# Transformer layer with causal biased attention, gated LoRA feed-forward and Strassen-style products

A Trainium2 kernel in raw Bass, and a series of changes to it. Each change is traced through the code, then its result is given.

The kernel normalises the tokens of two batch pairs and multiplies them by seven weight matrices, each in seven Strassen-style steps on operands split into high and low `F32R` parts. Step n uses four PSUM banks, 0 to 3 or 4 to 7 by parity, and the scalar and vector engines drain them, raising `s_drain_a` or `s_drain_v`. Projection results go to DRAM and come back as `q`, `k` and `v` for 128 attention units, grouped in 32 sets of four heads. For each unit the tensor engine issues scores, transposes and the value product, while output-projection parts of earlier sets go through the two `fill` banks and are added into `acc`. All ordering between engines and DMA queues is by explicit counting semaphores.

## The inputs

The reference program's inputs, by name, type and shape:

~~~text
L0_attn_hidden_states: float32 [4, 512, 1024]
L0_attn_w_qkv: float32 [1024, 6144]
L0_attn_w_o: float32 [4096, 1024]
L0_ffn_W: float32 [1024, 1024]
L0_ffn_b: float32 [1024]
L0_ffn_A: float32 [64, 1024]
L0_ffn_B: float32 [1024, 64]
L0_ffn_gate_w: float32 [4, 1024]
L0_ffn_gate_b: float32 [4]
~~~

## The kernel

This version passes the check below. Parts that the changes do not touch are left out, as marked.

~~~python
from contextlib import ExitStack
import numpy as np
import concourse.bass as bass
from concourse import mybir
ALU = mybir.AluOpType
ACT = mybir.ActivationFunctionType
AX = mybir.AxisListType
F32 = mybir.dt.float32
F32R = mybir.dt.float32r
P = 128
HIDDEN = 1024
HEADS = 32
KV_HEADS = 8
G = HEADS // KV_HEADS
D = 128
BATCH = 4
SEQ = 512
TOKENS = BATCH * SEQ
SCALE = float(D) ** -0.5
EPS = 1e-5
RANKS = (8, 16, 32, 64)
R = max(RANKS)
E = len(RANKS)
MASKED = 1e36
AG = R + E
LK = R + 1
PAIRS = BATCH // 2
TT = 8
KT = 4
QT = SEQ // P
NP = QT * (QT + 1) // 2 * P
OFF = [P * (i * (i + 1) // 2) for i in range(QT)]
TOFF = {0: 0, 1: 512, 3: 896, 2: 1024}
MATRICES = 7
VALUES, KEYS, FFN, Q0, Q1, Q2, Q3 = range(MATRICES)
QUERIES = {Q0: 0, Q1: 1, Q2: 2, Q3: 3}
STEPS = 7
STARTS = (0, 1, 3)
LAST = Q3
TOTAL = PAIRS * MATRICES * STEPS
UNITS = BATCH * HEADS
SETS = UNITS // G
PARTS = 2 * STEPS
SHARES = (range(0, 4), range(4, 7), range(7, 11), range(11, 14))
OUT_SUMS = ((0, 3), (0, 2), (0, 6), (0, 4), (1, 3), (1, 2), (1, 6), (1, 4))
SUM_SHARES = (range(0, 3), range(3, 4), range(4, 7), range(7, 8))
GROUPS = KV_HEADS
GROUP_UNITS = SETS // GROUPS * G
WO_SUMS = (4, 2, 3, 5)
WO_SUMS_IN = {7: (4,), 8: (2, 3), 9: (5,)}
WO_ORDER = (0, 1, 3, 2, 4, 5, 6)
HIGHS_FIRST = {10: (4, 5)}
HIGHS_LAST = {8: (0, 1), 9: (3, 2), 10: (6,)}
LOWS_EARLY = {10: (2,)}
LOWS_MIDDLE = {9: (0, 1), 10: (4,)}
LOWS_LAST = {9: (3,), 10: (5, 6)}
def block_program(nc, x, w_all, w_o, w_ag, w_lora, gate_b, consts, out):
    with ExitStack() as ctx:
        base = 16512
        def at(name, offset, shape, dt=F32):
            return nc.alloc_sbuf_tensor_at(name, shape, dt, offset=base + offset)
        def sem(name):
            return ctx.enter_context(nc.semaphore(name))
        K = 1024
        x_hi = at("x_hi", 0, [P, STEPS, KT, SEQ], F32R)
        x_lo = at("x_lo", 56 * K, [P, STEPS, KT, SEQ], F32R)
        x_raw = at("x_raw", 56 * K, [P, STEPS, KT, SEQ])
# ... lines 68 to 112 left out
        pt_lo = at("pt_lo", 71 * K, [P, NP], F32R)
        wo = at("wo", 76 * K, [P, STEPS, 2, 1024], F32R)
        op_hi = at("op_hi", 132 * K, [P, PARTS, 2, P], F32R)
        op_lo = at("op_lo", 146 * K, [P, PARTS, 2, P], F32R)
        op_raw = at("op_raw", 146 * K, [P, PARTS, 2, P])
        wo_sum = at("wo_sum", 76 * K, [P, STEPS, 2, 1024])
        acc = at("acc", 172 * K, [P, TT, HIDDEN])
        qk_s = nc.dram_tensor("qk_s", (BATCH, HEADS + KV_HEADS, P, 2, SEQ), F32).ap()
        v_s = nc.dram_tensor("v_s", (BATCH, KV_HEADS, P, 2, QT, D), F32).ap()
        acc_s = nc.dram_tensor("acc_s", (TOKENS, HIDDEN), F32).ap()
        lora_s = nc.dram_tensor("lora_s", (2, LK, HIDDEN), F32).ap()
        banks = [ctx.enter_context(nc.psum_tensor(f"ps{i}", [P, 512], F32)) for i in range(8)]
        ps_c, ps_b, ps_a, ps_t0, ps_t1, ps_o = banks[0:6]
        fill = banks[6:8]
        score_bank = {3: ps_c[:, :], 2: ps_b[:, 0:3 * P], 0: ps_a[:, 0:P], 1: ps_a[:, P:3 * P]}
        t_banks = [(ps_t0, 0, 512), (ps_t1, 512, 512), (ps_o, 1024, 256)]
        s_ident = sem("s_ident")
        s_const = sem("s_const")
        s_rows = [sem(f"s_rows{i}") for i in range(TT)]
        s_raw = [sem(f"s_raw{i}") for i in range(4)]
        s_link = sem("s_link")
        s_var = sem("s_var")
        s_std = sem("s_std")
        s_rstd = sem("s_rstd")
        s_xn = sem("s_xn")
        s_xt = sem("s_xt")
        s_x0_hi = sem("s_x0_hi")
        s_x0_lo = sem("s_x0_lo")
# ... lines 141 to 178 left out
        s_u_hi = sem("s_u_hi")
        s_u_lo = sem("s_u_lo")
        s_q = [sem(f"s_q{i}") for i in range(2)]
        s_k = [sem(f"s_k{i}") for i in range(2)]
        s_v = [sem(f"s_v{i}") for i in range(2)]
        s_wo_raw = [sem(f"s_wo_raw{i}") for i in range(4)]
        s_wo_sum = sem("s_wo_sum")
        s_wo_hi = sem("s_wo_hi")
        s_wo_lo = sem("s_wo_lo")
        s_bias = sem("s_bias")
        s_scores = sem("s_scores")
        s_neg_max = sem("s_neg_max")
        s_exp = sem("s_exp")
        s_inv = sem("s_inv")
        s_probs = sem("s_probs")
        s_pt = sem("s_pt")
        s_pt_hi = sem("s_pt_hi")
        s_pt_lo = sem("s_pt_lo")
        s_o = sem("s_o")
# ... lines 198 to 204 left out
        s_out = [sem(f"s_out{i}") for i in range(TT)]
        def number(pr, m, st):
            return (pr * MATRICES + m) * STEPS + st
        def place(n):
            return n // (MATRICES * STEPS), n // STEPS % MATRICES, n % STEPS
        def bank_of(n, s):
            return banks[4 * (n % 2) + s]
        def by_act(n):
            _, m, st = place(n)
            return m != FFN and st in (0, 2, 3)
        def drained(n, s):
            before = sum(by_act(i) == by_act(n) for i in range(n))
            return (s_drain_a if by_act(n) else s_drain_v), 4 * before + s + 1
        def split(n, half):
            return 2 * n + half + 1
        def sums(pr, m):
            return 4 * (pr * MATRICES + m)
        def plain(pr, m):
            return pr * (MATRICES - 1) + m - (m > FFN)
        def stored_h(pr, m, i):
            return 16 * (4 * plain(pr, m) + i)
        def stored(pr, m, i):
            return 16 * (2 * (pr * MATRICES + m) + i)
        def stores_h(pr, m, i):
            return stored_h(pr, m, i) + 16 * 3 * (4 * pr + (min(i, 4) if m == VALUES else 4))
        def stores_r(pr, m, i):
            return stored(pr, m, i) + 16 * 3 * (2 * pr + (min(i, 2) if m == VALUES else 2))
        WEIGHT = (0, 1, 0, 3, 2, 1, 3)
        SUM = {2: 3, 3: 1, 4: 2, 5: 4}
        def loaded(pr, m, st):
            g = pr * MATRICES + m
            return 16 * ((2 * g + 2) if st == 6 else (2 * g + 1) if WEIGHT[st] == 3 else g + 1)
        def turned(pr, t):
            return [bank_of(number(pr, VALUES, 0 if t == 0 else 1), c) for c in range(4)]
        def in_tiles(bank):
            return bank[:, :].rearrange("p (k c) -> p k c", k=KT)
        def unit(n):
            return n // (2 * G) % PAIRS, n // GROUP_UNITS, n // G % 2, n % G
        def fills(n):
            s, c = (n - 2) // G - 1, (n - 2) % G
            if s < 0 or s >= SETS:
                return []
            return [(s, part // STEPS, part % STEPS) for part in SHARES[c]]
        def shaped(n):
            s, c = (n - 1) // G - 1, (n - 1) % G
            if not 0 <= s < SETS:
                return s, [], []
            return s, [OUT_SUMS[i] for i in SUM_SHARES[c]], list(SHARES[c])
        def at_blocks(s, tile):
            one, two = at_raw[s % 2]
            first, second = slice(tile * P, (tile + 1) * P), slice((tile + 2) * P, (tile + 3) * P)
            return one[:, :, first], two[:, :, first], one[:, :, second], two[:, :, second]
        def op_source(s, part):
            tile, k = part // STEPS, part % STEPS
            b11, b21, _, b22 = at_blocks(s, tile)
            return {0: b11, 1: b21, 5: b22}.get(k, op_raw[:, part])
        def making(n, table):
            group, place_ = (n + G) // GROUP_UNITS, (n + G) % GROUP_UNITS
            return [(group, i) for i in table.get(place_, ())] if group < GROUPS else []
        def summed(group, step):
            return len(WO_SUMS) * group + WO_SUMS.index(step) + 1
        def made(group, step):
            return STEPS * group + WO_ORDER.index(step) + 1
        def used(group, step):
            return PARTS * (SETS // GROUPS * group - 1) + STEPS + step + 1
        def wo_source(step):
            return {0: wo_raw[0][:, :], 1: wo_raw[1][:, :], 6: wo_raw[3][:, :], 4: wo_raw[2][:, :],
                    5: wo_raw[1][:, :]}.get(step, wo_sum[:, step, 1])
        block = ctx.enter_context(nc.Block())
        @block.sync
        def _(sp):
            sp.dma_start(ident[:, :], consts[:, SEQ:SEQ + P]).then_inc(s_ident, 16)
            def tokens(pr, t):
                if pr:
                    sp.wait_ge(s_bank, 4 * (number(pr - 1, LAST, t + 2) + 1))
                for j in range(2):
                    sp.dma_start(rows[:, 2 * t + j, :],
                                 x[bass.ds((pr * 2 + j) * SEQ + t * P, P), :]).then_inc(s_rows[2 * t + j], 16)
            def weights(pr, m, i, st):
                if st is not None:
                    sp.wait_ge(s_w_lo, split(number(pr, m, 0) + st, 1))
                sp.dma_start(raw[i][:, :], w_all[m, i]).then_inc(s_raw[i], 16)
            tokens(0, 0)
# ... lines 288 to 293 left out
            for pr in range(PAIRS):
                for m in range(MATRICES):
# ... lines 296 to 299 left out
                    if follow is not None:
                        sp.wait_ge(s_sum, sums(pr, m) + 4)
                        sp.wait_ge(s_w_lo, split(number(pr, m, 2), 1))
                        sp.dma_start(raw[0][:, :], w_all[follow, 0]).then_inc(s_raw[0], 16)
                    sp.wait_ge(s_w_lo, split(number(pr, m, 3), 1))
                    sp.dma_start(raw[3][:, :], w_all[m, 3]).then_inc(s_raw[3], 16)
                    if m == LAST and follow is not None:
                        tokens(pr + 1, 0)
                    if follow is not None:
                        sp.wait_ge(s_w_lo, split(number(pr, m, 4), 1))
                        sp.dma_start(raw[2][:, :], w_all[follow, 2]).then_inc(s_raw[2], 16)
                        if m == LAST:
                            tokens(pr + 1, 1)
                        sp.wait_ge(s_w_lo, split(number(pr, m, 5), 1))
                        sp.dma_start(raw[1][:, :], w_all[follow, 1]).then_inc(s_raw[1], 16)
                        if m == LAST:
                            tokens(pr + 1, 2)
                        sp.wait_ge(s_w_lo, split(number(pr, m, 6), 1))
                        sp.dma_start(raw[3][:, :], w_all[follow, 3]).then_inc(s_raw[3], 16)
                        if m == LAST:
                            tokens(pr + 1, 3)
            def out_block(group, i):
                half, pair = i // 2, i % 2
                head = group * G + 2 * pair
                sp.dma_start(wo_raw[i][:, :].rearrange("p (h c) -> p h c", h=2),
                             w_o[bass.ds(head * P, 2 * P), half * 512:(half + 1) * 512].rearrange("(h p) c -> p h c", p=P)
                             ).then_inc(s_wo_raw[i], 16)
            def out_weights(n):
                if n in (1, 2):
                    sp.wait_ge(s_bank, 4 * TOTAL)
                    for i in ((0, 2), (1, 3))[n - 1]:
                        out_block(0, i)
                group = n // GROUP_UNITS
                if n % GROUP_UNITS == 2 * G + 2 and group + 1 < GROUPS:
                    sp.wait_ge(s_wo_lo, STEPS * (group + 1))
                    sp.wait_ge(s_wo_sum, len(WO_SUMS) * (group + 1))
                    for i in range(4):
                        out_block(group + 1, i)
            def sums_home(pr, b, t):
                return bass.ds((pr * TT + b * QT + t) * P, P)
            def take_in(s, tile):
                pr, _, b, _ = unit(s * G)
                for t in (tile, tile + 2):
                    if s >= 2:
                        sp.wait_ge(s_out[b * QT + t], 16 * (s // 2))
                    sp.dma_start(acc[:, b * QT + t, :], acc_s[sums_home(pr, b, t), :]).then_inc(s_acc_in[b * QT + t], 16)
            def put_out(s, tile):
                pr, g, b, _ = unit(s * G)
                sp.wait_ge(s_acc, PARTS * s + STEPS * (tile + 1))
                for t in (tile, tile + 2):
                    to = out if g == GROUPS - 1 else acc_s
                    sp.dma_start(to[sums_home(pr, b, t), :], acc[:, b * QT + t, :]).then_inc(s_out[b * QT + t], 16)
            def sums_in_and_out(n):
                if n == 3:
                    sp.wait_ge(s_store_h, stores_h(2, VALUES, 0))
                    sp.wait_ge(s_store_a, stores_r(2, VALUES, 0))
                    sp.wait_ge(s_store_b, stores_r(2, VALUES, 0))
                if n in range(3, 7):
                    take_in((n - 3) // 2, (n - 3) % 2)
                for s in range(SETS):
                    since = n - G * s - 10
                    if since in (0, 2):
                        put_out(s, since // 2)
                    if since in (1, 3) and s + 2 < SETS:
                        take_in(s + 2, since // 2)
            sp.wait_ge(s_bank, 4 * (number(PAIRS - 1, LAST, 2) + 1))
            for n in range(UNITS):
                pr, g, b, h = unit(n)
                s = n // G
                if n == 0:
                    sp.wait_ge(s_store_h, stores_h(1, VALUES, 0))
                    sp.wait_ge(s_store_a, stores_r(1, VALUES, 0))
                    sp.wait_ge(s_store_b, stores_r(1, VALUES, 0))
                if n >= 2:
                    sp.wait_ge(s_scores, 3 * (n - 1))
                if h == 0:
                    sp.dma_start(k[:, s % 2].bitcast(F32), qk_s[pr * 2 + b, HEADS + g]).then_inc(s_k[s % 2], 16)
                sp.dma_start(q[:, n % 2].bitcast(F32), qk_s[pr * 2 + b, g * G + h]).then_inc(s_q[n % 2], 16)
                if h == 0:
                    if n >= 2 * G:
                        sp.wait_ge(s_o, n - G)
                    sp.dma_start(v[:, s % 2].bitcast(F32),
                                 v_s[pr * 2 + b, g].rearrange("p l t d -> p l (t d)")).then_inc(s_v[s % 2], 16)
                out_weights(n)
                sums_in_and_out(n)
            for n in range(UNITS, UNITS + 3 * G):
                sums_in_and_out(n)
            for tt in range(TT):
                sp.wait_ge(s_out[tt], 16 * SETS // 2)
        @block.gpsimd
        def _(pool):
            pool.dma_start(gbias[:, :], gate_b.partition_broadcast(P)).then_inc(s_const, 16)
            pool.dma_start(slopes[:, :], consts[:, SEQ + P:SEQ + P + HEADS]).then_inc(s_const, 16)
            pool.dma_start(lora_raw[0:LK, :], w_lora).then_inc(s_lora_raw, 16)
            def differences(pr, t):
                i, mine = pr * QT + t, slice(t * P, (t + 1) * P)
                t3, t2, t4 = x_raw[:, 4, :, mine], x_raw[:, 2, :, mine], x_raw[:, 6, :, mine]
                b21, t1, b22 = x_raw[:, 1, :, mine], x_raw[:, 3, :, mine], x_raw[:, 5, :, mine]
# ... lines 398 to 401 left out
                if pr and t == 0:
                    pool.wait_ge(s_bank, 4 * number(pr, VALUES, 0))
                pool.wait_ge(s_x_raw, 3 * i + 3)
                pool.wait_ge(s_t, 3 * i + 2)
                nc.gpsimd.tensor_tensor(t4, b21, t2, ALU.subtract).then_inc(s_t, 1)
            differences(0, 0)
            def store(m, pr, i, j, level, source, signal):
                b = pr * 2 + j
                if m == VALUES:
                    for t in range(QT):
                        pool.dma_start(v_s[b, 4 * i:4 * i + 4, :, level, t, :].rearrange("g p d -> p g d"),
                                       source[:, t, :].rearrange("p (g d) -> p g d", g=4)).then_inc(signal, 16)
                    return
                first = (HEADS if m == KEYS else 8 * QUERIES[m]) + 4 * i
                pool.dma_start(qk_s[b, first:first + 4, :, level, :].rearrange("h p c -> p h c"),
                               source).then_inc(signal, 16)
            def block_of(dram, pr, i, j):
                b = pr * 2 + j
                return dram[bass.ds(b * SEQ, SEQ), i * 512:(i + 1) * 512].rearrange("(t p) c -> p t c", p=P)
            for pr in range(PAIRS):
                for m in range(MATRICES):
# ... lines 423 to 431 left out
                    if m == FFN:
# ... lines 433 to 440 left out
                        pool.dma_start(res_b[:, :, :], block_of(x, pr, 0, 1)).then_inc(s_before_b, 16)
                        pool.wait_ge(s_drain_v, drained(number(pr, m, 1), 3)[1])
                        pool.dma_start(block_of(acc_s, pr, 0, 0), res_a[:, :, :]).then_inc(s_store_a, 16)
                        pool.wait_ge(s_store_a, stores_r(pr, m, 1))
                        pool.dma_start(res_a[:, :, :], block_of(x, pr, 1, 1)).then_inc(s_before_a, 16)
                        pool.wait_ge(s_drain_v, drained(number(pr, m, 4), 3)[1])
                        pool.dma_start(block_of(acc_s, pr, 1, 1), res_a[:, :, :]).then_inc(s_store_a, 16)
                        pool.wait_ge(s_drain_v, drained(number(pr, m, 5), 3)[1])
                        pool.dma_start(block_of(acc_s, pr, 0, 1), res_b[:, :, :]).then_inc(s_store_b, 16)
                        pool.wait_ge(s_store_b, stores_r(pr, m, 1))
                        pool.dma_start(res_b[:, :, :], block_of(x, pr, 1, 0)).then_inc(s_before_b, 16)
                        pool.wait_ge(s_drain_v, drained(number(pr, m, 6), 3)[1])
                        pool.dma_start(block_of(acc_s, pr, 1, 0), res_b[:, :, :]).then_inc(s_store_b, 16)
                        continue
                    for c, (i, j, res, signal) in enumerate(((0, 0, res_a, s_store_a), (1, 1, res_a, s_store_a),
                                                             (0, 1, res_b, s_store_b))):
                        pool.wait_ge(s_res_hi, lo + c + 1)
                        store(m, pr, i, j, 0, res_hi[:, :, :].bitcast(F32), s_store_h)
                        pool.wait_ge(s_res_lo, lo + c + 1)
                        store(m, pr, i, j, 1, res[:, :, :], signal)
                    if m == LAST and pr == PAIRS - 1:
                        pool.wait_ge(s_bank, 4 * (number(pr, m, 4) + 1))
                        pool.dma_start(dist[:, :], consts[:, 0:SEQ]).then_inc(s_const, 16)
                    pool.wait_ge(s_last_hi, 4 * (plain(pr, m) + 1))
                    store(m, pr, 1, 0, 0, res_hi[:, :, :].bitcast(F32), s_store_h)
                    pool.wait_ge(s_drain_v, drained(number(pr, m, 6), 3)[1])
                    store(m, pr, 1, 0, 1, res_b[:, :, :], s_store_b)
                    if m == LAST and pr + 1 < PAIRS:
                        differences(pr + 1, 0)
            def out_sum(s, tile, k):
                b11, b21, b12, b22 = at_blocks(s, tile)
                to = op_raw[:, tile * STEPS + k]
# ... lines 473 to 485 left out
            def wo_sums(group, step):
# ... lines 487 to 497 left out
                elif step in (2, 3):
                    pool.wait_ge(s_bank, 4 * TOTAL)
                if step != 4:
                    pool.wait_ge(s_wo_sum, summed(group, 4 if step == 2 else 2))
                if step == 5:
                    pool.wait_ge(s_wo_lo, made(group, 1))
# ... lines 504 to 518 left out
        def _(pe):
            def product(to, st, mv, start, stop):
                (st_hi, st_lo), (mv_hi, mv_lo) = st, mv
                pe.matmul(to, st_hi, mv_hi, start=start, stop=False, skip_group_check=True)
                pe.matmul(to, st_hi, mv_lo, start=False, stop=False, skip_group_check=True)
                return pe.matmul(to, st_lo, mv_hi, start=False, stop=stop, skip_group_check=True)
# ... lines 525 to 534 left out
            def free(n, s):
                if n >= 2:
                    pe.wait_ge(*drained(n - 2, s))
            def weights_ready(n, half):
                pe.wait_ge(s_w_lo, split(n, half))
            def lora(to, s, half, operands):
                mine, cols = slice(s * P, (s + 1) * P), slice(half * 512, (half + 1) * 512)
                u_h, u_l = operands
                return product(to[:, :], (u_h[0:LK, mine], u_l[0:LK, mine]),
                               (lora_hi[0:LK, cols], lora_lo[0:LK, cols]), False, True)
            first_batch, second_batch = [(u_hi[:, j * SEQ:(j + 1) * SEQ], u_lo[:, j * SEQ:(j + 1) * SEQ]) for j in range(2)]
            LORA = {1: (0, first_batch), 4: (1, second_batch), 5: (0, second_batch), 6: (1, (d_hi, d_lo))}
            def step(pr, m, st):
                n = number(pr, m, st)
                extra = LORA.get(st) if m == FFN else None
                if m == VALUES and st == 1:
                    pe.wait_ge(s_x0_lo, QT * (pr + 1))
                    pe.wait_ge(s_x_raw, 3 * QT * (pr + 1))
                for kt in range(KT):
                    if kt % 2 == 0:
                        weights_ready(n, kt // 2)
                        if m == VALUES and st >= 2:
                            pe.wait_ge(s_x_lo, 10 * pr + 2 * (st - 2) + kt // 2 + 1)
                    if kt == 2:
                        between(pr, m, st)
                    for s in range(4):
                        if kt == 0:
                            free(n, s)
                            if m == VALUES and st == 1:
                                pe.wait_ge(s_x1_lo, QT * pr + s + 1)
                        last = product(bank_of(n, s)[:, :], *operand(n, kt, s),
                                       kt == 0 and st in STARTS, kt == KT - 1 and extra is None)
                        if kt == KT - 1 and extra is not None:
                            if st == 1 and s == 0:
                                pe.wait_ge(s_u_lo, 3 * (pr + 1))
                                pe.wait_ge(s_lora_in, 32 * (pr + 1))
                            last = lora(bank_of(n, s), s, *extra)
                        if kt == 1 and s == 3:
                            last.then_inc(s_first, 1)
                        if kt == KT - 1:
                            last.then_inc(s_bank, 1)
            def turn(pr, t):
                for c, bank in enumerate(turned(pr, t)):
# ... lines 578 to 580 left out
                    if t == 0 and pr:
                        pe.wait_ge(*drained(number(pr, VALUES, 0) - 2, c))
                    if t == 1 and pr:
                        pe.wait_ge(*drained(number(pr, VALUES, 0) - 1, c))
                    if t >= 2:
                        pe.wait_ge(s_x0_lo, pr * QT + t)
# ... lines 587 to 592 left out
            def first_tile(pr, t):
# ... lines 594 to 598 left out
                for kt in range(KT):
# ... lines 600 to 602 left out
                    if t == 3 and kt == 1:
                        last.then_inc(s_first, 1)
                last.then_inc(s_bank, 1)
            def first_step(pr):
                turn(pr, 1)
# ... lines 608 to 613 left out
            def between(pr, m, st):
                n = number(pr, m, st)
                one, two, three = (bank_of(n + 1, s) for s in range(3))
                if m == VALUES and st == 6:
                    pe.wait_ge(*drained(n - 1, 0))
                    pe.wait_ge(*drained(n - 1, 1))
                    pe.wait_ge(s_ag_lo, pr + 1)
                    for to, parts in ((one, ((0, 0), (1, 1))), (two, ((0, 3), (0, 0), (1, 5)))):
# ... lines 622 to 629 left out
                if m == KEYS and st == 2:
                    pe.wait_ge(*drained(n - 1, 0))
                    pe.wait_ge(*drained(n - 1, 1))
                    pe.wait_ge(s_ag_row, 2 * pr + 2)
                    for half, to in enumerate((one, two)):
# ... lines 635 to 639 left out
                if m == KEYS and st == 6:
                    for s in range(3):
                        pe.wait_ge(*drained(n - 1, s))
                    pe.wait_ge(s_u, pr + 1)
                    for half, to in enumerate((one, two)):
# ... lines 645 to 649 left out
                if m == LAST and st == 6:
                    if pr + 1 < PAIRS:
                        turn(pr + 1, 0)
                    else:
                        for s in range(3):
                            pe.wait_ge(*drained(n - 1, s))
                        scores(0)
            def after_between(pr, m, st):
                if m == KEYS and st == 0:
                    pe.wait_ge(s_ag_row, 2 * pr + 2)
                if m == KEYS and st == 3:
                    pe.wait_ge(s_ag_out, 2 * (pr + 1))
                if m == KEYS + 1 and st == 0:
                    pe.wait_ge(s_u_lo, 3 * (pr + 1))
            def scores(n):
                s = n // G
                if n % G == 0:
                    pe.wait_ge(s_k[s % 2], 16 * (s // 2 + 1))
                pe.wait_ge(s_q[n % 2], 16 * (n // 2 + 1))
                for c, i in enumerate((3, 2, 0, 1)):
                    if n and i != 1:
                        pe.wait_ge(s_neg_max, QT * (n - 1) + (c + 1 if i else 4))
                    cut, keys = slice(i * P, (i + 1) * P), slice(0, (i + 1) * P)
                    last = product(score_bank[i], (q[:, n % 2, 0, cut], q[:, n % 2, 1, cut]),
                                   (k[:, s % 2, 0, keys], k[:, s % 2, 1, keys]), True, True)
                    if i != 0:
                        last.then_inc(s_scores, 1)
            def transposes(n):
                pe.wait_ge(s_probs, n + 1)
                for (to, _, _), blocks in zip(t_banks, (
                        [(0, i) for i in range(4)], [(1, 1), (1, 2), (1, 3), (3, 3)], [(2, 2), (2, 3)])):
                    if to is ps_o and n:
                        pe.wait_ge(s_at_raw, n)
                    for c, (j, i) in enumerate(blocks):
                        last = pe.transpose(to[:, c * P:(c + 1) * P],
                                            probs[:, n % 2, OFF[i] + j * P:OFF[i] + (j + 1) * P], ident[:, :])
                    last.then_inc(s_pt, 1)
# ... lines 687 to 697 left out
            def fill_in(s, tile, k):
                part = tile * STEPS + k
                f = PARTS * s + part
                if s % (SETS // GROUPS) == 0 and tile == 0:
                    pe.wait_ge(s_wo_lo, made(s // (SETS // GROUPS), k))
                pe.wait_ge(s_op_lo, f + 1)
                if f >= 2:
                    pe.wait_ge(s_acc, f - 1)
                for kt in range(2):
                    cols = slice(kt * 512, (kt + 1) * 512)
                    last = product(fill[f % 2][:, :], (op_hi[:, part, kt, :], op_lo[:, part, kt, :]),
                                   (wo[:, k, 0, cols], wo[:, k, 1, cols]), kt == 0 and k in STARTS, kt == 1)
                last.then_inc(s_fill, 1)
            pe.wait_ge(s_ident, 16)
            turn(0, 0)
            for pr in range(PAIRS):
                first_step(pr)
                for m in range(MATRICES):
                    for st in range(1 if m == VALUES else 0, STEPS):
                        after_between(pr, m, st)
                        step(pr, m, st)
            for n in (TOTAL - 2, TOTAL - 1):
                for s in range(4):
                    pe.wait_ge(*drained(n, s))
            for n in range(UNITS + G + 2):
                if 1 <= n < UNITS:
                    scores(n)
                todo = fills(n)
                for f in todo[:1]:
                    fill_in(*f)
                if 1 <= n <= UNITS:
                    transposes(n - 1)
                for f in todo[1:3]:
                    fill_in(*f)
                if 1 <= n <= UNITS:
                    attend(n - 1)
                for f in todo[3:]:
                    fill_in(*f)
        @block.scalar
        def _(act):
            def high(to, source, signal):
                nc.scalar.activation(to, source, ACT.Copy).then_inc(signal, 1)
            def weights(n, half):
# ... lines 741 to 744 left out
                if before >= 0:
                    if before % 2:
                        act.wait_ge(s_bank, 4 * (before // 2 + 1))
                    else:
                        act.wait_ge(s_first, before // 2 + 1)
# ... lines 750 to 755 left out
            def deviation(pr, t):
                act.wait_ge(s_var, pr * QT + t + 1)
                two = slice(2 * t, 2 * t + 2)
                nc.scalar.activation(root[:, two], root[:, two], ACT.Sqrt).then_inc(s_std, 1)
# ... lines 760 to 773 left out
            def second_tile(pr, t):
                i, mine = pr * QT + t, slice(t * P, (t + 1) * P)
                act.wait_ge(s_x_raw, 3 * i + 3)
                high(x_hi[:, 1, :, mine], x_raw[:, 1, :, mine], s_x1_hi)
# ... lines 778 to 785 left out
            def later_operand(pr, m, st, half):
                if m != VALUES or st not in range(1, STEPS - 1):
                    return
                act.wait_ge(s_t, 3 * QT * (pr + 1))
                high(x_hi[:, st + 1, 2 * half:2 * half + 2, :], x_raw[:, st + 1, 2 * half:2 * half + 2, :], s_x_hi)
            def leave(n):
# ... lines 792 to 794 left out
                if st in (0, 2, 3):
# ... lines 796 to 798 left out
                    else:
                        act.wait_ge(s_store_a, stores_r(pr, m, 0 if st == 0 else 1))
                    for s in range(4):
                        act.wait_ge(s_bank, 4 * n + s + 1)
                        high(res[:, s, :], bank_of(n, s)[:, :], s_drain_a)
                    return
                i = {1: 0, 4: 1, 5: 2, 6: 3}[st]
                if st == 6:
                    act.wait_ge(s_store_h, stores_h(pr, m, 3))
                    act.wait_ge(s_res_lo, 3 * plain(pr, m) + 3)
                    for s in range(4):
                        act.wait_ge(s_bank, 4 * n + s + 1)
                        high(res_hi[:, s, :], bank_of(n, s)[:, :], s_last_hi)
                    return
# ... lines 813 to 815 left out
                if m == VALUES and st == 1 and pr == 0:
                    act.wait_ge(s_lora_s, 32)
                act.wait_ge(*drained(n, 3))
                high(res_hi[:, :, :], (res_b if st == 5 else res_a)[:, :, :], s_res_hi)
            def gate_parts(pr, m, st):
# ... lines 821 to 850 left out
            def transposed(n):
                for i, (ps, to, width) in enumerate(t_banks):
                    act.wait_ge(s_pt, 3 * n + i + 1)
                    high(pt_hi[:, to:to + width], ps[:, 0:width], s_pt_hi)
# ... lines 855 to 881 left out
            def out_split(group, step):
                if group:
                    act.wait_ge(s_fill, used(group, step))
                else:
                    act.wait_ge(s_bank, 4 * TOTAL)
                if step in WO_SUMS:
                    act.wait_ge(s_wo_sum, summed(group, step))
# ... lines 889 to 936 left out
        def _(dve):
            links = [0]
            def link(ins):
                links[0] += 1
                ins.then_inc(s_link, 1)
                dve.wait_ge(s_link, links[0])
            def low(to, source, high, signal):
                nc.vector.tensor_tensor(to, source, high.bitcast(F32), ALU.subtract).then_inc(signal, 1)
# ... lines 945 to 950 left out
            def deviation(pr, t):
                for j in range(2):
                    dve.wait_ge(s_rows[2 * t + j], 16 * (pr + 1))
                    for half in range(2):
                        last = nc.vector.bn_stats(stats[:, j, half, :],
                                                  rows[:, 2 * t + j, half * 512:(half + 1) * 512])
                link(last)
                for j in range(2):
                    last = nc.vector.bn_aggr(moments[:, 2 * t + j, :], stats[:, j])
                link(last)
                two = slice(2 * t, 2 * t + 2)
                nc.vector.tensor_scalar(root[:, two], moments[:, two, 1], EPS, None, ALU.add).then_inc(s_var, 1)
            def reciprocals(pr, t):
                i = pr * QT + t
                two = slice(2 * t, 2 * t + 2)
                mean, variance = moments[:, two, 0], moments[:, two, 1]
                dve.wait_ge(s_std, i + 1)
                link(nc.vector.reciprocal(rstd[:, two], root[:, two]))
                link(nc.vector.scalar_tensor_tensor(newton[:, two], variance, EPS, rstd[:, two], ALU.add, ALU.mult))
                link(nc.vector.scalar_tensor_tensor(newton[:, two], newton[:, two], -0.5, rstd[:, two], ALU.mult, ALU.mult))
                link(nc.vector.scalar_tensor_tensor(rstd[:, two], newton[:, two], 1.5, rstd[:, two], ALU.add, ALU.mult))
                nc.vector.scalar_tensor_tensor(shift[:, two], mean, -1.0, rstd[:, two], ALU.mult,
                                               ALU.mult).then_inc(s_rstd, 1)
# ... lines 974 to 980 left out
            def second_tile(pr, t):
                i, mine = pr * QT + t, slice(t * P, (t + 1) * P)
                dve.wait_ge(s_x1_hi, i + 1)
                dve.wait_ge(s_t, 3 * i + 3)
                low(x_lo[:, 1, :, mine], x_raw[:, 1, :, mine], x_hi[:, 1, :, mine], s_x1_lo)
# ... lines 986 to 999 left out
            def weight_sums(pr, m, st):
                a11, a12, a21, a22 = (r[:, :] for r in raw)
                g = pr * MATRICES + m
                if st == 0:
# ... lines 1004 to 1007 left out
                    nc.vector.tensor_tensor(a21, a11, a21, ALU.subtract).then_inc(s_sum, 1)
                    dve.wait_ge(s_w_lo, split(number(pr, m, 0), 1))
                    dve.wait_ge(s_sum, sums(pr, m) + 2)
                    nc.vector.tensor_tensor(a11, a22, a11, ALU.subtract).then_inc(s_sum, 1)
                if st == 1:
                    dve.wait_ge(s_w_lo, split(number(pr, m, 1), 1))
                    dve.wait_ge(s_sum, sums(pr, m) + 3)
                    nc.vector.tensor_tensor(a12, a12, a11, ALU.subtract).then_inc(s_sum, 1)
            def add(res, n, s):
                dve.wait_ge(s_bank, 4 * n + s + 1)
                nc.vector.tensor_tensor(res[:, s, :], bank_of(n, s)[:, :], res[:, s, :], ALU.add).then_inc(s_drain_v, 1)
            def leave(n):
                pr, m, st = place(n)
                if m == FFN:
# ... lines 1022 to 1026 left out
                    if st in (1, 4, 5):
                        dve.wait_ge(s_drain_v, drained({1: n - 1, 4: n - 1, 5: n - 3}[st], 3)[1])
                    for s in range(4):
                        add(res, n, s)
                    return
                if st in (1, 4, 5):
                    res = res_b if st == 5 else res_a
                    for s in range(4):
                        dve.wait_ge(*drained({1: n - 1, 4: n - 1, 5: n - 3}[st], s))
                        add(res, n, s)
                if st == 6:
# ... lines 1038 to 1067 left out
            def gate_parts(pr, m, st):
# ... lines 1069 to 1074 left out
                if m == KEYS and st == 3:
                    dve.wait_ge(s_const, 32)
                    dve.wait_ge(s_ag_out, 2 * (pr + 1))
                    gate_scores()
# ... lines 1079 to 1087 left out
            def ahead(pr, m, st):
# ... lines 1089 to 1091 left out
                        reciprocals(pr + 1, 0)
                    if st == 5:
                        deviation(pr + 1, 1)
                        reciprocals(pr + 1, 1)
                    if st == 6:
                        turned_tile(pr + 1, 0)
                        deviation(pr + 1, 2)
                        reciprocals(pr + 1, 2)
                if m == LAST and pr + 1 == PAIRS and st == 6:
                    dve.wait_ge(s_const, 48)
                    for h in range(G):
                        bias_of(0, h)
                    maxima(0)
            def gate_scores():
                z, d = gate_buf[:, 0], gate_buf[:, 1]
                link(nc.vector.tensor_tensor(z, ag_out[:, :, R:AG],
                                             gbias[:, :].unsqueeze(1).to_broadcast([P, TT, E]), ALU.add))
                link(nc.vector.tensor_reduce(gate_col[:, 0], z, AX.X, ALU.max))
                nc.vector.tensor_tensor(d, z, gate_col[:, 0].unsqueeze(2).to_broadcast([P, TT, E]),
                                        ALU.subtract).then_inc(s_gate, 1)
# ... lines 1112 to 1122 left out
            def gate_masks():
# ... lines 1124 to 1135 left out
                        w.unsqueeze(2).to_broadcast([P, TT, rank - low_rank]), ALU.mult)
                link(last)
                nc.vector.tensor_tensor(d_mask[:, :, :], u_mask[:, 0:QT, :], u_mask[:, QT:TT, :],
                                        ALU.subtract).then_inc(s_u, 1)
            def bias_of(g, h):
                nc.vector.tensor_scalar(bias[:, h, :], dist[:, :], slopes[:, g * G + h:g * G + h + 1], None,
                                        ALU.mult).then_inc(s_bias, 1)
            def maxima(n):
                pr, g, b, h = unit(n)
                dve.wait_ge(s_bias, g * G + h + 1)
                if n >= 2:
                    dve.wait_ge(s_pt, 3 * (n - 1))
                for c, i in enumerate((3, 2, 0, 1)):
                    if i != 1:
                        dve.wait_ge(s_scores, 3 * n + c + 1)
                    nc.vector.tensor_tensor_reduce(
                        out=probs[:, n % 2, OFF[i]:OFF[i] + (i + 1) * P], in0=score_bank[i],
                        in1=bias[:, h, SEQ - (i + 1) * P:SEQ], scale=-SCALE, scalar=3e38,
                        op0=ALU.add, op1=ALU.min, accum_out=neg_max[:, i:i + 1]).then_inc(s_neg_max, 1)
                if b == 1 and pr == PAIRS - 1 and g + 1 < GROUPS:
                    dve.wait_ge(s_neg_max, QT * (n + 1))
                    bias_of(g + 1, h)
            def inverses(n):
                dve.wait_ge(s_exp, QT * (n + 1))
                if n:
                    dve.wait_ge(s_probs, n)
                nc.vector.reciprocal(row_inv[:, :], row_sum[:, :]).then_inc(s_inv, 1)
            def transposed(n):
                for i, (ps, to, width) in enumerate(t_banks):
                    dve.wait_ge(s_pt_hi, 3 * n + i + 1)
                    low(pt_lo[:, to:to + width], ps[:, 0:width], pt_hi[:, to:to + width], s_pt_lo)
            def add_fill(s, tile, k):
                b = s % 2
                f = PARTS * s + tile * STEPS + k
                half, second = {0: (0, 0), 1: (0, 0), 2: (0, 1), 3: (1, 1), 4: (1, 1), 5: (0, 1), 6: (1, 0)}[k]
                tt = b * QT + 2 * second + tile
                dve.wait_ge(s_acc_in[tt], 16 * (s // 2 + 1))
                dve.wait_ge(s_fill, f + 1)
                before = f - {1: 1, 4: 1, 5: 3}.get(k, 7)
                if before >= 0:
                    dve.wait_ge(s_acc, before + 1)
                to = acc[:, tt, half * 512:(half + 1) * 512]
                nc.vector.tensor_tensor(to, fill[f % 2][:, :], to, ALU.add).then_inc(s_acc, 1)
            def out_split(group, step):
                dve.wait_ge(s_wo_hi, made(group, step))
                if step == 2:
                    dve.wait_ge(s_wo_sum, len(WO_SUMS) * (group + 1))
                low(wo[:, step, 1], wo_source(step), wo[:, step, 0], s_wo_lo)
# ... lines 1184 to 1240 left out
def blocks(matrix):
    return matrix.reshape(2, KT, P, 2, 512).transpose(3, 0, 2, 1, 4).reshape(4, P, KT * 512)
def kernel(L0_attn_hidden_states, L0_attn_w_qkv, L0_attn_w_o, L0_ffn_W, L0_ffn_b, L0_ffn_A, L0_ffn_B,
# ... lines 1244 to 1262 left out
    args = [nc.dram_tensor(n, a.shape, F32, kind="ExternalInput").ap() for n, a in arrays.items()]
    out = nc.dram_tensor("out", (TOKENS, HIDDEN), F32, kind="ExternalOutput").ap()
# ... lines 1265 to 1268 left out
~~~

## The check

Each version is built for the chip and then run in the instruction-level simulator with its race detector on. The run must end, and the outputs must be finite and agree with the reference within bounds. A version can fail by a data race (a PSUM bank conflict among them), a semaphore race, a deadlock, NaN or inf, wrong values, a read of memory that it has not written, or a refusal by the build. The simulator fills memory that was never written with NaN and refuses most reads of bytes that still belong to an earlier tile.

## Change 1, to the kernel above

This one passes the check and is taken as given; a later change starts from it.

~~~diff
--- before.py
+++ after.py
@@ -48,12 +48,12 @@
 GROUP_UNITS = SETS // GROUPS * G
 WO_SUMS = (4, 2, 3, 5)
 WO_SUMS_IN = {7: (4,), 8: (2, 3), 9: (5,)}
-WO_ORDER = (0, 1, 3, 2, 4, 5, 6)
-HIGHS_FIRST = {10: (4, 5)}
-HIGHS_LAST = {8: (0, 1), 9: (3, 2), 10: (6,)}
-LOWS_EARLY = {10: (2,)}
-LOWS_MIDDLE = {9: (0, 1), 10: (4,)}
-LOWS_LAST = {9: (3,), 10: (5, 6)}
+WO_ORDER = (0, 1, 3, 2, 4, 6, 5)
+HIGHS_FIRST = {10: (4, 6)}
+HIGHS_LAST = {8: (0, 1), 9: (3, 2), 10: (5,)}
+LOWS_EARLY = {9: (0,), 10: (2,)}
+LOWS_MIDDLE = {9: (1,), 10: (4,)}
+LOWS_LAST = {9: (3,), 10: (6, 5)}
 def block_program(nc, x, w_all, w_o, w_ag, w_lora, gate_b, consts, out):
     with ExitStack() as ctx:
         base = 16512
@@ -128,6 +128,7 @@
         t_banks = [(ps_t0, 0, 512), (ps_t1, 512, 512), (ps_o, 1024, 256)]
         s_ident = sem("s_ident")
         s_const = sem("s_const")
+        s_dist = sem("s_dist")
         s_rows = [sem(f"s_rows{i}") for i in range(TT)]
         s_raw = [sem(f"s_raw{i}") for i in range(4)]
         s_link = sem("s_link")
@@ -380,6 +381,9 @@
                         sp.wait_ge(s_o, n - G)
                     sp.dma_start(v[:, s % 2].bitcast(F32),
                                  v_s[pr * 2 + b, g].rearrange("p l t d -> p l (t d)")).then_inc(s_v[s % 2], 16)
+                if n == 0:
+                    sp.wait_ge(s_bank, 4 * (number(PAIRS - 1, LAST, 4) + 1))
+                    sp.dma_start(dist[:, :], consts[:, 0:SEQ]).then_inc(s_dist, 16)
                 out_weights(n)
                 sums_in_and_out(n)
             for n in range(UNITS, UNITS + 3 * G):
@@ -458,9 +462,6 @@
                         store(m, pr, i, j, 0, res_hi[:, :, :].bitcast(F32), s_store_h)
                         pool.wait_ge(s_res_lo, lo + c + 1)
                         store(m, pr, i, j, 1, res[:, :, :], signal)
-                    if m == LAST and pr == PAIRS - 1:
-                        pool.wait_ge(s_bank, 4 * (number(pr, m, 4) + 1))
-                        pool.dma_start(dist[:, :], consts[:, 0:SEQ]).then_inc(s_const, 16)
                     pool.wait_ge(s_last_hi, 4 * (plain(pr, m) + 1))
                     store(m, pr, 1, 0, 0, res_hi[:, :, :].bitcast(F32), s_store_h)
                     pool.wait_ge(s_drain_v, drained(number(pr, m, 6), 3)[1])
@@ -716,9 +717,6 @@
                     for st in range(1 if m == VALUES else 0, STEPS):
                         after_between(pr, m, st)
                         step(pr, m, st)
-            for n in (TOTAL - 2, TOTAL - 1):
-                for s in range(4):
-                    pe.wait_ge(*drained(n, s))
             for n in range(UNITS + G + 2):
                 if 1 <= n < UNITS:
                     scores(n)
@@ -1098,7 +1096,7 @@
                         deviation(pr + 1, 2)
                         reciprocals(pr + 1, 2)
                 if m == LAST and pr + 1 == PAIRS and st == 6:
-                    dve.wait_ge(s_const, 48)
+                    dve.wait_ge(s_dist, 16)
                     for h in range(G):
                         bias_of(0, h)
                     maxima(0)
~~~

## Change 2, to the kernel above

~~~diff
--- before.py
+++ after.py
@@ -44,7 +44,7 @@
 SHARES = (range(0, 4), range(4, 7), range(7, 11), range(11, 14))
 OUT_SUMS = ((0, 3), (0, 2), (0, 6), (0, 4), (1, 3), (1, 2), (1, 6), (1, 4))
 SUM_SHARES = (range(0, 3), range(3, 4), range(4, 7), range(7, 8))
-GROUPS = KV_HEADS
+GROUPS = PAIRS * KV_HEADS
 GROUP_UNITS = SETS // GROUPS * G
 WO_SUMS = (4, 2, 3, 5)
 WO_SUMS_IN = {7: (4,), 8: (2, 3), 9: (5,)}
@@ -239,7 +239,7 @@
         def in_tiles(bank):
             return bank[:, :].rearrange("p (k c) -> p k c", k=KT)
         def unit(n):
-            return n // (2 * G) % PAIRS, n // GROUP_UNITS, n // G % 2, n % G
+            return n // (UNITS // PAIRS), n // GROUP_UNITS % KV_HEADS, n // G % 2, n % G
         def fills(n):
             s, c = (n - 2) // G - 1, (n - 2) % G
             if s < 0 or s >= SETS:
@@ -259,8 +259,8 @@
             b11, b21, _, b22 = at_blocks(s, tile)
             return {0: b11, 1: b21, 5: b22}.get(k, op_raw[:, part])
         def making(n, table):
-            group, place_ = (n + G) // GROUP_UNITS, (n + G) % GROUP_UNITS
-            return [(group, i) for i in table.get(place_, ())] if group < GROUPS else []
+            group, place_ = (n - 3) // GROUP_UNITS, (n - 3) % GROUP_UNITS + 7
+            return [(group, i) for i in table.get(place_, ())] if 0 <= group < GROUPS else []
         def summed(group, step):
             return len(WO_SUMS) * group + WO_SUMS.index(step) + 1
         def made(group, step):
@@ -320,7 +320,7 @@
                             tokens(pr + 1, 3)
             def out_block(group, i):
                 half, pair = i // 2, i % 2
-                head = group * G + 2 * pair
+                head = group % KV_HEADS * G + 2 * pair
                 sp.dma_start(wo_raw[i][:, :].rearrange("p (h c) -> p h c", h=2),
                              w_o[bass.ds(head * P, 2 * P), half * 512:(half + 1) * 512].rearrange("(h p) c -> p h c", p=P)
                              ).then_inc(s_wo_raw[i], 16)
@@ -330,7 +330,7 @@
                     for i in ((0, 2), (1, 3))[n - 1]:
                         out_block(0, i)
                 group = n // GROUP_UNITS
-                if n % GROUP_UNITS == 2 * G + 2 and group + 1 < GROUPS:
+                if n % GROUP_UNITS == 7 and group + 1 < GROUPS:
                     sp.wait_ge(s_wo_lo, STEPS * (group + 1))
                     sp.wait_ge(s_wo_sum, len(WO_SUMS) * (group + 1))
                     for i in range(4):
@@ -340,15 +340,14 @@
             def take_in(s, tile):
                 pr, _, b, _ = unit(s * G)
                 for t in (tile, tile + 2):
-                    if s >= 2:
-                        sp.wait_ge(s_out[b * QT + t], 16 * (s // 2))
+                    if pr:
+                        sp.wait_ge(s_out[b * QT + t], 16)
                     sp.dma_start(acc[:, b * QT + t, :], acc_s[sums_home(pr, b, t), :]).then_inc(s_acc_in[b * QT + t], 16)
             def put_out(s, tile):
-                pr, g, b, _ = unit(s * G)
+                pr, _, b, _ = unit(s * G)
                 sp.wait_ge(s_acc, PARTS * s + STEPS * (tile + 1))
                 for t in (tile, tile + 2):
-                    to = out if g == GROUPS - 1 else acc_s
-                    sp.dma_start(to[sums_home(pr, b, t), :], acc[:, b * QT + t, :]).then_inc(s_out[b * QT + t], 16)
+                    sp.dma_start(out[sums_home(pr, b, t), :], acc[:, b * QT + t, :]).then_inc(s_out[b * QT + t], 16)
             def sums_in_and_out(n):
                 if n == 3:
                     sp.wait_ge(s_store_h, stores_h(2, VALUES, 0))
@@ -357,10 +356,10 @@
                 if n in range(3, 7):
                     take_in((n - 3) // 2, (n - 3) % 2)
                 for s in range(SETS):
-                    since = n - G * s - 10
-                    if since in (0, 2):
+                    last, since = s % (SETS // PAIRS) >= SETS // PAIRS - 2, n - G * s - 10
+                    if last and since in (0, 2):
                         put_out(s, since // 2)
-                    if since in (1, 3) and s + 2 < SETS:
+                    if last and since in (1, 3) and s + 2 < SETS:
                         take_in(s + 2, since // 2)
             sp.wait_ge(s_bank, 4 * (number(PAIRS - 1, LAST, 2) + 1))
             for n in range(UNITS):
@@ -385,7 +384,7 @@
             for n in range(UNITS, UNITS + 3 * G):
                 sums_in_and_out(n)
             for tt in range(TT):
-                sp.wait_ge(s_out[tt], 16 * SETS // 2)
+                sp.wait_ge(s_out[tt], 16 * PAIRS)
         @block.gpsimd
         def _(pool):
             pool.dma_start(gbias[:, :], gate_b.partition_broadcast(P)).then_inc(s_const, 16)
@@ -1142,7 +1141,7 @@
                                         ALU.mult).then_inc(s_bias, 1)
             def maxima(n):
                 pr, g, b, h = unit(n)
-                dve.wait_ge(s_bias, g * G + h + 1)
+                dve.wait_ge(s_bias, (pr * KV_HEADS + g) * G + h + 1)
                 if n >= 2:
                     dve.wait_ge(s_pt, 3 * (n - 1))
                 for c, i in enumerate((3, 2, 0, 1)):
@@ -1152,9 +1151,9 @@
                         out=probs[:, n % 2, OFF[i]:OFF[i] + (i + 1) * P], in0=score_bank[i],
                         in1=bias[:, h, SEQ - (i + 1) * P:SEQ], scale=-SCALE, scalar=3e38,
                         op0=ALU.add, op1=ALU.min, accum_out=neg_max[:, i:i + 1]).then_inc(s_neg_max, 1)
-                if b == 1 and pr == PAIRS - 1 and g + 1 < GROUPS:
+                if b == 1 and n + G < UNITS:
                     dve.wait_ge(s_neg_max, QT * (n + 1))
-                    bias_of(g + 1, h)
+                    bias_of((g + 1) % KV_HEADS, h)
             def inverses(n):
                 dve.wait_ge(s_exp, QT * (n + 1))
                 if n:
@@ -1169,7 +1168,7 @@
                 f = PARTS * s + tile * STEPS + k
                 half, second = {0: (0, 0), 1: (0, 0), 2: (0, 1), 3: (1, 1), 4: (1, 1), 5: (0, 1), 6: (1, 0)}[k]
                 tt = b * QT + 2 * second + tile
-                dve.wait_ge(s_acc_in[tt], 16 * (s // 2 + 1))
+                dve.wait_ge(s_acc_in[tt], 16 * (s // (SETS // PAIRS) + 1))
                 dve.wait_ge(s_fill, f + 1)
                 before = f - {1: 1, 4: 1, 5: 3}.get(k, 7)
                 if before >= 0:
~~~

The change runs attention one batch pair at a time, doubling `GROUPS`, keeping `acc` on chip across a pair's heads and reloading output weights and biases per pair. Two things are to be checked: whether `take_in`, `put_out` and `add_fill` agree on `s_acc_in`, `s_acc` and `s_out` counts, and whether the reload at `n % GROUP_UNITS == 7` overwrites `wo_raw` only after its last read without blocking progress.

With `GROUPS` at 16, `GROUP_UNITS` is 8 and `unit` puts sets 0 to 15 in pair 0, the rest in pair 1. `take_in` runs for sets 0 and 1, then for 16 and 17 after sets 14 and 15, so each `s_acc_in` reaches 16 and then 32, the numbers `add_fill` awaits. `put_out` waits for `s_acc` at 14s + 7(tile + 1), every add of that tile, and runs for sets 14, 15, 30 and 31. Each `s_out` thus reaches 32, the closing wait; the second `take_in` needs 16. Across sets, `before` is at least 14s - 7, past set s - 2's last add, 14s - 15.

Group g's sums and splits fall at `making` passes 8g + 3 to 8g + 6. The reload at pass 8g + 7 waits for 7(g + 1) lows and 4(g + 1) sums, and each low waits for its high, so the readers of `wo_raw` are done. Highs await at most 28g fills, issued by pass 8g + 5. Query loads through unit 8g + 7 already precede the reload's waits, so no circle forms.

Verdict: it passes the check.

Result: the version passed the check.

## Change 3, on top of change 1

~~~diff
--- before.py
+++ after.py
@@ -723,6 +723,10 @@
                 todo = fills(n)
                 for f in todo[:1]:
                     fill_in(*f)
+                if n == 1:
+                    pe.wait_ge(*drained(TOTAL - 2, 3))
+                    for s in range(4):
+                        pe.wait_ge(*drained(TOTAL - 1, s))
                 if 1 <= n <= UNITS:
                     transposes(n - 1)
                 for f in todo[1:3]:
~~~

The change adds, at `n == 1` between `scores(1)` and `transposes(0)`, tensor-engine waits for bank 3 of `TOTAL - 2` and all four banks of `TOTAL - 1` to be drained. Two things are to be checked: whether every bank `scores(1)` writes before these waits is already released, and whether the awaited `s_drain_v` counts are reached without needing `transposes(0)` or later tensor work.

`scores(1)` writes `ps_c`, `ps_b` and `ps_a`, which are banks 0 to 2. Step 96 is the last projection in them, and `between` at `m == LAST and st == 6` waits on `drained(n - 1, s)` for three banks, counts 241 to 243, before `scores(0)`. `scores(1)` then waits for `s_neg_max` at 1, 2 and 4, which `maxima(0)` raises as it reads each block. The three banks are released on both accounts.

The added waits ask `s_drain_v` for 244 to 248. The adds of step 96 wait for `s_bank` up to 388 and the highs of step 97 up to 392, all raised before the attention loop. `maxima(0)` needs three `s_scores` from `scores(0)` and `s_dist`, whose copy, in pass 0 of the sync queue, follows waits for pair 0's stores and for `s_bank` at 384. The kernel above asks for these same counts ahead of `scores(1)`, so the vector engine's way to 248 holds no need for `transposes(0)`; the `s_dist` wait adds none. The waits are met, and `transposes(0)` writes banks 3 to 5 after their drains.

Verdict: it passes the check.

Result: the version passed the check.

## Change 4, on top of change 3

~~~diff
--- before.py
+++ after.py
@@ -462,6 +462,9 @@
                         store(m, pr, i, j, 0, res_hi[:, :, :].bitcast(F32), s_store_h)
                         pool.wait_ge(s_res_lo, lo + c + 1)
                         store(m, pr, i, j, 1, res[:, :, :], signal)
+                    if m == LAST and pr == PAIRS - 1:
+                        pool.wait_ge(s_bank, 4 * (number(pr, m, 4) + 1))
+                        pool.dma_start(dist[:, :], consts[:, 0:SEQ]).then_inc(s_const, 16)
                     pool.wait_ge(s_last_hi, 4 * (plain(pr, m) + 1))
                     store(m, pr, 1, 0, 0, res_hi[:, :, :].bitcast(F32), s_store_h)
                     pool.wait_ge(s_drain_v, drained(number(pr, m, 6), 3)[1])
~~~

The change adds a load of `dist` on the gpsimd queue, signalling `s_const`, beside the sync-queue load that signals `s_dist`. Two things are to be checked: whether both writes of `dist` are ordered against each other and against the reads in `bias_of`, and whether every wait on `s_const` still implies that `gbias` and `slopes` have landed.

The sync copy of `dist` waits for `s_bank` at 384 and signals `s_dist`; `dve.wait_ge(s_dist, 16)` then releases four `bias_of` reads, which signal `s_bias`. The added gpsimd copy follows `s_bank` at 384 and its stores' `s_res_hi` and `s_res_lo` waits. In the kernel above the vector engine waited for this very copy before `bias_of`, so the lows those stores need precede the reads on its queue. None of these signals tells gpsimd that the reads are over, so its rewrite of `dist` is unordered against them.

The Trainium skill's DMA page leaves only completion semaphores to order copies, so the two writes are unordered too. The sync write completes before any read, so a gpsimd write that lands after the reads meets them as its nearest accesses. Both carry `consts[:, 0:SEQ]`, so a chip would read equal bytes; the race rule is what breaks.

For `s_const`, the wait for 32 in `KEYS` is first passed in pair 0, when only `gbias` and `slopes`, 16 each, can supply it. That place holds; the unordered write remains.

Verdict: it fails with a data race.

Result: the version failed with a data race.

~~~text
RaceCondition: Single-core race (core 0)
WRITE(dist_101) without proper synchronization with prior op READ(dist_101) which is DVE instruction #745, but this WRITE is only synchronized with DVE instructions through #741. The current op is SDMA packets on SWDGE queue 0 (qPoolDynamic) engines 0,1,2,3,4,5,6,7,8,9,10,11,12,13,14,15 (#167 on engine 0).
Prior Instruction I-25751 : DVE TensorScalarPtr out=[dt.float32@bias_102_set+1536:[[2048, 128], [1, 512]]] in=[dt.float32@dist_101_set:[[512, 128], [1, 512]], dt.float32@slopes_85_set+3:[[32, 128], [1, 1]]] op0=AluOpType.mult reverse0=False op1=AluOpType.bypass reverse1=False apply_transpose=False is_tensor_scalar_addr=False is_scalar_tensor_tensor=False is_tensor_tensor_scan=False negate_second_output=False  update:S[s_bias]++1
[cut]
~~~
